# A change to a kernel

A Trainium2 kernel in raw Bass. Each change is traced through the code before it is run; then its result is given, and at the end why.

## The inputs

The reference program's inputs, by name, type and shape:

~~~text
x: float32 [16, 100, 512]
cond_1024: float32 [16, 512]
ctx_1024: float32 [16, 722, 512]
L0_xcond_W_mod: float32 [512, 3072]
L0_xcond_b_mod: float32 [3072]
L0_xcond_W_qkv: float32 [512, 1536]
L0_xcond_b_qkv: float32 [1536]
L0_xcond_W_proj: float32 [512, 512]
L0_xcond_b_proj: float32 [512]
L0_xcond_W_qc: float32 [512, 512]
L0_xcond_b_qc: float32 [512]
L0_xcond_W_kvc: float32 [512, 1024]
L0_xcond_b_kvc: float32 [1024]
L0_xcond_W_cproj: float32 [512, 512]
L0_xcond_b_cproj: float32 [512]
L0_xcond_W_mlp1: float32 [512, 2048]
L0_xcond_b_mlp1: float32 [2048]
L0_xcond_W_mlp2: float32 [2048, 512]
L0_xcond_b_mlp2: float32 [512]
~~~

## The kernel

This version passes the check below. Parts that the changes do not touch are left out, as marked.

~~~python
from contextlib import ExitStack
import concourse.bass as bass
from concourse import mybir
F32 = mybir.dt.float32
F32R = mybir.dt.float32r
I32 = mybir.dt.int32
ALU = mybir.AluOpType
ACT = mybir.ActivationFunctionType
AX = mybir.AxisListType
P = 128
B, N, D = 16, 100, 512
S = 722
NH, HD = 16, 32
MLP = 4 * D
FC = D // P
MC = MLP // P
GROUP_BATCHES = 4
GROUPS = B // GROUP_BATCHES
GT = GROUP_BATCHES * N
# ... lines 20 to 28 left out
for _name, _n in (("mod", 24), ("qk", 8), ("v", 4), ("proj", 4), ("qc", 4), ("kc", 4), ("vc", 4),
                  ("cproj", 4), ("mlp1", 16), ("mlp2", 4)):
    BIAS_OF[_name] = slice(_at, _at + _n)
# ... lines 32 to 42 left out
        before = base + SEED_STEPS + 3 * r
# ... lines 44 to 49 left out
def newton_rsqrt(pool, consts, sem, base, mean_var, var_eps, guess, work, neg_mean):
    def after(n):
        wait_apart(pool, consts, sem, base + n)
# ... lines 53 to 62 left out
def wait_apart(eng, consts, sem, value):
    if not isinstance(value, int):
        value = eng.snap(eng.to_reg(value))
    eng.wait_ge(consts, 48)
    eng.wait_ge(sem, value)
def product3(pe, out, lhs_hi, lhs_lo, rhs_hi, rhs_lo, chunks):
    for c in range(chunks):
        pe.matmul(out, lhs_hi(c), rhs_hi(c), start=(c == 0), stop=False)
        pe.matmul(out, lhs_hi(c), rhs_lo(c), start=False, stop=False)
        last = pe.matmul(out, lhs_lo(c), rhs_hi(c), start=False, stop=(c == chunks - 1))
    return last
class Shared:
    def __init__(self, nc, ctx):
        def sb(name, shape, dt=F32):
            return ctx.enter_context(nc.sbuf_tensor(name, shape, dt))
# ... lines 78 to 84 left out
        self.raw = sb("raw_weights", [P, 2, FC, 512])[:]
        self.consts = ctx.enter_context(nc.semaphore("consts"))
# ... lines 87 to 90 left out
def self_attention_stage(nc, sh, dram):
    GJ = GROUP_BATCHES
# ... lines 93 to 95 left out
    with ExitStack() as ctx:
        def sb(name, shape, dt=F32):
            return ctx.enter_context(nc.sbuf_tensor(name, shape, dt))
        def sem(name):
            return ctx.enter_context(nc.semaphore(name))
        bank = ctx.enter_context(nc.psum_tensor("bank1", [P, 8, 512], F32))
# ... lines 102 to 116 left out
        xm = sb("xm", [P, FC, GT])
# ... lines 118 to 128 left out
        a_hi = sb("a_hi", [P, FC, GT], F32R)
        a_lo = sb("a_lo", [P, FC, GT], F32R)
# ... lines 131 to 143 left out
        x_turned, xm_ready, x_split = sem("x_turned"), sem("xm_ready"), sem("x_split")
# ... lines 145 to 150 left out
        x1_turned, xn_back, xn_hi, xn_lo = (sem(n) for n in ("x1_turned", "xn_back", "xn_hi", "xn_lo"))
# ... lines 152 to 161 left out
        def groups(eng, front, body):
            front(0)
            with eng.Fori(0, GROUPS - 1) as g:
                body(g)
            body(GROUPS - 1, last=True)
        block = ctx.enter_context(nc.Block())
        @block.sync
        def _(sp):
            sp.dma_start(sh.bias, dram["bias_cols"]).then_inc(sh.consts, 16)
            sp.dma_start(sh.ident, dram["ident"]).then_inc(sh.consts, 16)
            sp.dma_start(sh.cond, dram["cond_t"]).then_inc(sh.consts, 16)
            def load_mod(m):
                if m >= 2:
                    sp.wait_ge(mod_mm, m - 1)
                sp.dma_start(sh.raw[:, m % 2], dram["w_mod"][:, :, m * 512:(m + 1) * 512]).then_inc(mod_landed[m % 2], 16)
            def load_weight(k):
                kind, q = chunks[k]
                raw, _, _ = weight(k)
                sp.dma_start(raw, dram["w_" + kind][:, :, q * 512:(q + 1) * 512]).then_inc(w_landed[k], 16)
# ... lines 181 to 187 left out
            for q in (1, 0):
                sp.wait_ge(mod_mm, 3 - q)
                sp.dma_start(sh.raw[:, q], dram["w_kvc"][:, :, q * 512:(q + 1) * 512]).then_inc(sh.kv_landed[q], 16)
            with sp.Fori(0, GROUPS) as g:
                wait_apart(sp, sh.consts, x1_stored, 16 * g)
                sp.wait_ge(x1_turned, GJ * g)
                sp.dma_start(xt[:], dram["x_t"][:, :, bass.ds(g * GT, GT)]).then_inc(xt_landed, 16)
                sp.wait_ge(x1_ready, FC * g + FC)
                sp.dma_start(dram["x1"][:, :, bass.ds(g * GT, GT)], xt[:]).then_inc(x1_stored, 16)
                sp.wait_ge(q_split, 2 * FC * g + 2 * FC)
                sp.dma_start(dram["q_hi"].rearrange("(f p) t -> p f t", p=P)[:, :, bass.ds(g * GT, GT)],
                             q_hi.bitcast(F32)).then_inc(q_stored, 16)
                sp.dma_start(dram["q_lo"].rearrange("(f p) t -> p f t", p=P)[:, :, bass.ds(g * GT, GT)],
                             q_lo.bitcast(F32)).then_inc(q_stored, 16)
            sp.wait_ge(x1_stored, 16 * GROUPS)
            sp.wait_ge(q_stored, 32 * GROUPS)
        @block.tensor
        def _(pe):
            def modulation(m):
# ... lines 207 to 209 left out
                for f in range(4):
                    for c in range(FC):
                        mm = pe.matmul(bank[:, m % 2, f * B:(f + 1) * B], sh.raw[:, m % 2, c, f * P:(f + 1) * P],
                                       sh.silu[:, c, :], start=(c == 0), stop=(c == FC - 1))
                mm.then_inc(mod_mm, 1)
            def turn_x(g, js, first=False):
                for j in js:
# ... lines 217 to 220 left out
                    if j >= 2:
                        pe.wait_ge(xm_ready, GJ * g + j - 1)
# ... lines 223 to 234 left out
            def body(g, last=False):
# ... lines 236 to 240 left out
                def product_qk(n):
# ... lines 242 to 245 left out
                    fs = slice(qk_tile(n) * P, (qk_tile(n) + 1) * P)
# ... lines 247 to 291 left out
                def project(c):
# ... lines 293 to 296 left out
                    for f in range(FC):
                        out, fs = bank[:, f, 0:GT], slice(f * P, (f + 1) * P)
                        pe.matmul(out, w_hi["proj"][:, c, fs], a_hi[:, c, :], start=(c == 0), stop=False)
                        pe.matmul(out, w_hi["proj"][:, c, fs], a_lo[:, c, :], start=False, stop=False)
                        mm = pe.matmul(out, w_lo["proj"][:, c, fs], a_hi[:, c, :], start=False, stop=(c == FC - 1))
# ... lines 302 to 304 left out
                pe.wait_ge(xm_ready, GJ * g + GJ)
# ... lines 306 to 330 left out
                if not last:
# ... lines 332 to 339 left out
                if not last:
                    turn_x(g + 1, (2, 3))
                for j in range(GJ):
# ... lines 343 to 350 left out
                    mm.then_inc(xn_back, 1)
                for f in range(FC):
                    if f == 0:
                        pe.wait_ge(xn_lo, GJ * g + GJ)
                    product3(pe, bank[:, f, 0:GT],
                             lambda c: w_hi["qc"][:, c, f * P:(f + 1) * P], lambda c: w_lo["qc"][:, c, f * P:(f + 1) * P],
                             lambda c: a_hi[:, c, :], lambda c: a_lo[:, c, :], FC).then_inc(q_mm, 1)
            groups(pe, front, body)
        @block.scalar
        def _(act):
            act.wait_ge(sh.consts, 48)
            act.activation(sh.silu, sh.cond, ACT.Silu).then_inc(silu_done, 1)
            def round_weights(ks):
                for k in ks:
                    raw, hi, _ = weight(k)
                    act.wait_ge(w_landed[k], 16)
                    act.activation(hi, raw, ACT.Copy).then_inc(w_hi_done, 1)
# ... lines 368 to 372 left out
            def modulate(g):
                for j in range(GJ):
# ... lines 375 to 378 left out
                    for f in range(FC):
                        last = act.activation(xm[:, f, j * N:(j + 1) * N], bank[:, 6 + j % 2, f * N:(f + 1) * N],
                                              ACT.Identity, bias=gp[:, f, j:j + 1], scale=gp[:, 4 + f, j:j + 1])
                    last.then_inc(xm_ready, 1)
            def body(g, last=False):
# ... lines 384 to 421 left out
                if not last:
                    modulate(g + 1)
                for j in range(GJ):
                    act.wait_ge(xn_back, GJ * g + j + 1)
                    act.activation(a_hi[:, :, j * N:(j + 1) * N],
# ... lines 427 to 434 left out
        def _(dve):
            dve.wait_ge(sh.consts, 48)
# ... lines 437 to 442 left out
            def split_weights(ks):
                for k in ks:
                    raw, hi, lo = weight(k)
                    dve.wait_ge(w_hi_done, k + 1)
                    dve.tensor_tensor(lo, raw, hi.bitcast(F32), ALU.subtract).then_inc(w_lo_done, 1)
# ... lines 448 to 450 left out
            def rstd_of_x(g):
                wait_apart(dve, sh.consts, st_a, GJ * g + GJ)
# ... lines 453 to 456 left out
            def normalise_x(g, js):
                dve.wait_ge(rstd_done_a, RSQRT_STEPS * g + RSQRT_STEPS)
                for j in js:
                    dve.tensor_scalar(x_tok[:, j, :], x_tok[:, j, :], mean_var_a[:, j, 0:1], rstd_a[:, j:j + 1],
                                      ALU.subtract, ALU.mult).then_inc(ln_a, 1)
            def split_x(g):
                for j in range(GJ):
                    sl = slice(j * N, (j + 1) * N)
                    dve.wait_ge(xm_ready, GJ * g + j + 1)
                    if j == 0:
                        dve.wait_ge(qk_mm, 2 * FC * g)
                    dve.tensor_copy(x_hi[:, :, sl], xm[:, :, sl]).then_inc(x_split, 1)
                    dve.wait_ge(x_split, 2 * GJ * g + 2 * j + 1)
                    dve.tensor_tensor(x_lo[:, :, sl], xm[:, :, sl], x_hi[:, :, sl].bitcast(F32),
                                      ALU.subtract).then_inc(x_split, 1)
# ... lines 472 to 488 left out
            def body(g, last=False):
# ... lines 490 to 492 left out
                def soften(u):
# ... lines 494 to 498 left out
                    dve.tensor_tensor(prob[u % 2][:].rearrange("p (b h) k -> p b h k", b=2), s,
                                      top[:, u % 2, :].rearrange("p (b h) -> p b h", b=2).unsqueeze(3).to_broadcast([N, 2, 4, N]),
                                      ALU.subtract).then_inc(sub_done, 1)
# ... lines 502 to 512 left out
                def split_att(f):
# ... lines 514 to 516 left out
                    dve.tensor_copy(a_hi[:, f, :], att_t[:]).then_inc(att_split, 1)
                    dve.wait_ge(att_split, 2 * FC * g + 2 * f + 1)
                    dve.tensor_tensor(a_lo[:, f, :], att_t[:], a_hi[:, f, :].bitcast(F32), ALU.subtract).then_inc(att_split, 1)
                for u in range(UNITS):
# ... lines 521 to 525 left out
                    if not last:
# ... lines 527 to 544 left out
                wait_apart(dve, sh.consts, st_b, GJ * g + GJ)
# ... lines 546 to 550 left out
                def lo_back(j):
                    sl = slice(j * N, (j + 1) * N)
                    dve.wait_ge(xn_hi, GJ * g + j + 1)
                    dve.tensor_tensor(a_lo[:, :, sl], bank[:, 4 + j % 2, 0:GT].rearrange("p (f t) -> p f t", f=FC),
                                      a_hi[:, :, sl].bitcast(F32), ALU.subtract).then_inc(xn_lo, 1)
                for j in range(GJ):
                    if j >= 2:
                        dve.wait_ge(xn_back, GJ * g + j - 1)
                    dve.tensor_scalar(xn[j % 2][:], bank[0:N, j, :], mean_var_b[:, j, 0:1], rstd_b[:, j:j + 1],
                                      ALU.subtract, ALU.mult).then_inc(ln_b, 1)
# ... lines 561 to 563 left out
                if not last:
                    split_x(g + 1)
                for f in range(FC):
# ... lines 567 to 569 left out
                    dve.tensor_tensor(q_lo[:, f, :], q32[f % 2][:], q_hi[:, f, :].bitcast(F32), ALU.subtract).then_inc(q_split, 1)
            groups(dve, front, body)
        @block.gpsimd
        def _(pool):
            pool.memset(v[:, :, :, HD:HD + 1], 1.0).then_inc(ones_set, 1)
            def load_x(g):
                pool.dma_start(x_tok[:], dram["x_tok"][:, bass.ds(g * GJ, GJ), :]).then_inc(x_landed, 16)
            def copy_modulation(g):
                pool.tensor_copy(gp[:], sh.mod[:, 0:8, bass.ds(g * GJ, GJ)]).then_inc(gp_ready, 1)
# ... lines 579 to 583 left out
            def body(g, last=False):
                wait_apart(pool, sh.consts, gated_done, FC * g)
                pool.tensor_copy(gate[:, 0:4, :], sh.mod[:, 8:12, bass.ds(g * GJ, GJ)]).then_inc(gate_ready, 1)
                pool.tensor_copy(gate[:, 4:8, :], sh.gate_bias[:, 0:4, bass.ds(g * GJ, GJ)]).then_inc(gate_ready, 1)
                if not last:
                    wait_apart(pool, sh.consts, x_turned, GJ * g + GJ)
                    load_x(g + 1)
                    wait_apart(pool, sh.consts, xm_ready, GJ * g + GJ)
                    copy_modulation(g + 1)
            groups(pool, front, body)
def cross_attention_stage(nc, sh, dram):
    TILES = [(t * P, min(P, S - t * P)) for t in range((S + P - 1) // P)]
    CT = len(TILES)
    HALF = S // 2
# ... lines 598 to 613 left out
    def done(seq, b, x):
        at = seq.index(x)
        if isinstance(b, int) and b < 0:
            return len([y for y in seq[:at + 1] if y not in OWN])
        if isinstance(b, int) and b == B - 1:
# ... lines 619 to 626 left out
    with ExitStack() as ctx:
        def sb(name, shape, dt=F32):
            return ctx.enter_context(nc.sbuf_tensor(name, shape, dt))
        def sem(name):
            return ctx.enter_context(nc.semaphore(name))
        bank = ctx.enter_context(nc.psum_tensor("bank2", [P, 8, 512], F32))
# ... lines 633 to 674 left out
        def steps(eng, step, modulation=None):
# ... lines 676 to 679 left out
            with eng.Fori(1, B - 2) as b:
                step(b)
            step(B - 2, last_ln=True)
            step(B - 1, last_ln=True, last=True)
        def own(b, last, x):
            if x in OWN:
                return not is_first(b)
            return not last
        def big_before(b, s, last):
            if s > 0:
                return [(b, x) for x in ENDS[s - 1] if x[0] != "T" and own(b, last, x)]
            return [] if is_first(b) else [(b - 1, x) for x in ENDS[NH - 1]]
        def turned_now(b, s, last):
            return [x for x in ENDS[s] if x[0] == "T" and own(b, last, x)]
        def is_first(b):
            return isinstance(b, int) and b < 0
        def is_int(b, n):
            return isinstance(b, int) and b == n
# ... lines 698 to 701 left out
        def _(sp):
            def load_ctx(m, t):
                at, n = TILES[t]
                sp.dma_start(c_raw[0:n, t, :], dram["ctx"][bass.ds(m, 1), at:at + n, :].rearrange("b s d -> (b s) d")
                             ).then_inc(ctx_landed[t], 16)
            def load_q(b, half):
                hs = slice(8 * half, 8 * half + 8)
                for i, name in enumerate(("q_hi", "q_hi", "q_lo")):
                    sp.dma_start(q_stack[i * HD:(i + 1) * HD, hs, :].bitcast(F32),
                                 dram[name].rearrange("(h d) t -> d h t", d=HD)[:, hs, bass.ds(b * N, N)]
                                 ).then_inc(q_landed[half], 16)
            def stack_k(f):
                for r in range(4):
                    rows = slice(r * HD, (r + 1) * HD)
# ... lines 716 to 718 left out
            def step(b, last_ln=False, last=False):
# ... lines 720 to 727 left out
                if not first:
                    wait_apart(sp, sh.consts, lo_done, splits_done(b, "K2b"))
# ... lines 730 to 734 left out
                    if not is_int(b, 0):
                        sp.wait_ge(att_ready, b)
                        sp.dma_start(dram["att"][:, bass.ds(b - 1, 1), :].rearrange("p b d -> p (b d)"), att[:]
                                     ).then_inc(att_stored, 16)
                if not last:
# ... lines 740 to 745 left out
            def load_modulation():
                sp.wait_ge(mod_mm, 1)
                sp.dma_start(sh.raw[:, 0], dram["w_mod"][:, :, 5 * 512:6 * 512]).then_inc(mod_landed[0], 16)
                sp.wait_ge(mod_mm, 2)
                sp.dma_start(sh.raw[:, 1], dram["w_cproj"]).then_inc(mod_landed[1], 16)
            for t in range(CT):
                load_ctx(0, t)
            for q in range(2):
                sp.wait_ge(w_lo_done, q + 1)
                sp.dma_start(sh.raw[:, q], dram["w_mod"][:, :, (3 + q) * 512:(4 + q) * 512]).then_inc(mod_landed[q], 16)
# ... lines 756 to 761 left out
        def _(pe):
            pe.wait_ge(w_lo_done, 2)
            pe.wait_ge(cleared, 3)
            def bank_freed(b, x):
                if x[0] == "T":
                    if x != "T0":
                        pe.wait_ge(lo_done, splits_done(b, f"T{int(x[1]) - 1}"))
                    elif not is_first(b) and not is_int(b, 0):
# ... lines 770 to 779 left out
            def piece(b, x):
# ... lines 781 to 787 left out
                elif x[0] == "V":
# ... lines 789 to 848 left out
            def step(b, last_ln=False, last=False):
                for s in range(NH):
                    if not is_first(b):
# ... lines 852 to 854 left out
                        elif not is_int(b, 0):
# ... lines 856 to 858 left out
                    for x in SLOTS[s]:
                        if own(b, last, x):
# ... lines 861 to 865 left out
                    elif s == 0 and not is_int(b, 0):
                        weigh(b - 1, 3)
            def modulation():
                for m in range(3):
# ... lines 870 to 872 left out
                    for f in range(4):
                        for c in range(FC):
                            mm = pe.matmul(bank[:, OUT + m % 2, f * B:(f + 1) * B], sh.raw[:, m % 2, c, f * P:(f + 1) * P],
# ... lines 876 to 883 left out
        def _(act):
            for q in range(2):
                act.wait_ge(sh.kv_landed[q], 16)
                act.activation(wkv_hi[:, :, q * 512:(q + 1) * 512], sh.raw[:, q], ACT.Copy).then_inc(w_hi_done, 1)
            def take(b, x):
# ... lines 889 to 894 left out
                elif x[0] == "V":
# ... lines 896 to 922 left out
            def step(b, last_ln=False, last=False):
                for s in range(NH):
                    for its_step, x in big_before(b, s, last):
                        take(its_step, x)
                    if not is_first(b):
                        if s >= 1:
                            copy_probs(b, s - 1)
                        elif not is_int(b, 0):
                            copy_probs(b - 1, NH - 1)
                    for x in turned_now(b, s, last):
# ... lines 933 to 939 left out
        def _(dve):
            for q in range(2):
                sl = slice(q * 512, (q + 1) * 512)
                dve.wait_ge(w_hi_done, q + 1)
                dve.tensor_tensor(wkv_lo[:, :, sl], sh.raw[:, q], wkv_hi[:, :, sl].bitcast(F32), ALU.subtract).then_inc(w_lo_done, 1)
# ... lines 945 to 949 left out
            def ln_seed(m):
                dve.wait_ge(st_done, CT * (m + 1))
                if not is_int(m, 0):
                    wait_apart(dve, sh.consts, ctx_normed, CT * m)
# ... lines 954 to 958 left out
            def take(b, x):
# ... lines 960 to 963 left out
                if x[0] == "T":
                    at, n = TILES[int(x[1])]
                    dve.tensor_tensor(c_lo[:, :, at:at + n], src.rearrange("p (c s) -> p c s", c=FC)[:, :, 0:n],
                                      c_hi[:, :, at:at + n].bitcast(F32), ALU.subtract).then_inc(lo_done, 1)
                else:
                    f, half = int(x[1]), "ab".index(x[2])
                    sl = slice(half * HALF, (half + 1) * HALF)
                    dve.scalar_tensor_tensor(out=k_lo[:, f % 2, sl], in0=src[:, half:half + HALF], scalar=sh.b("kc", f),
                                             in1=k_hi[:, f % 2, sl].bitcast(F32), op0=ALU.add, op1=ALU.subtract
# ... lines 973 to 982 left out
            def invert_totals(b, half):
                hs = slice(8 * half, 8 * half + 8)
# ... lines 985 to 997 left out
            def step(b, last_ln=False, last=False):
                for s in range(NH):
# ... lines 1000 to 1004 left out
                    for its_step, x in big_before(b, s, last):
                        take(its_step, x)
                    if not is_first(b):
                        if s >= 1:
                            copy_probs(b, s - 1)
                        elif again:
# ... lines 1011 to 1015 left out
                    for x in turned_now(b, s, last):
# ... lines 1017 to 1045 left out
        def _(pool):
# ... lines 1047 to 1049 left out
            def normalise_ctx(m):
                wait_apart(pool, sh.consts, seed_done, SEED_STEPS * (m + 1))
                newton_rsqrt(pool, sh.consts, newton_done, NEWTON_STEPS * m, mean_var[:], var_eps[:], rstd[:],
                             newton_work[:], neg_mean[:])
                pool.wait_ge(newton_done, NEWTON_STEPS * (m + 1))
                for t, (at, n) in enumerate(TILES):
                    if not is_int(m, 0):
                        wait_apart(pool, sh.consts, piece_mm, pieces_done(m - 2, f"T{t}"))
                    pool.tensor_scalar(c_norm[0:n, t, :], c_raw[0:n, t, :], neg_mean[0:n, t:t + 1], rstd[0:n, t:t + 1],
                                       ALU.add, ALU.mult).then_inc(ctx_normed, 1)
            def move_v(b, half):
                pool.wait_ge(v_copied, CT * (b + 1))
                if not is_int(b, 0):
                    wait_apart(pool, sh.consts, pv_mm, 4 * (b - 1) + 2 * half + 2)
                pool.tensor_copy(v_now[:, :, 256 * half:256 * half + 256], v_next[:, :, 256 * half:256 * half + 256]
                                 ).then_inc(v_moved[half], 1)
            def step(b, last_ln=False, last=False):
                if not is_first(b):
                    move_v(b, 1)
                if not last_ln:
                    normalise_ctx(b + 2)
                if not last:
                    move_v(b + 1, 0)
            normalise_ctx(0)
            steps(pool, step)
def mlp_stage(nc, sh, dram):
    GJ = GROUP_BATCHES
    PAIRS = GROUPS // 2
    HB = 2
    AHEAD = 4
    quarters = [("w_mlp1", q) for q in range(4)] + [("w_mlp2", q) for q in (3, 2, 1, 0)]
    with ExitStack() as ctx:
        def sb(name, shape, dt=F32):
            return ctx.enter_context(nc.sbuf_tensor(name, shape, dt))
        def sem(name):
            return ctx.enter_context(nc.semaphore(name))
        bank = ctx.enter_context(nc.psum_tensor("bank3", [P, 8, 512], F32))
        wc_hi, wc_lo = sb("wc_hi", [P, FC, D], F32R), sb("wc_lo", [P, FC, D], F32R)
        w1_hi = sb("w1_hi", [P, FC, MLP], F32R)
        with ExitStack() as place:
            w1_raw = place.enter_context(nc.sbuf_tensor("w1_raw", [P, FC, MLP], F32))
        w1_lo = sb("w1_lo", [P, FC, MLP], F32R)
        a_tok = [sb("a_tok", [N, GJ, D])[:]]
        a_hi, a_lo = [sb("a_hi3", [P, FC, GT], F32R)[:]], [sb("a_lo3", [P, FC, GT], F32R)[:]]
        xt, xm = [sb("xt3", [P, FC, GT])[:]], [sb("xm3", [P, FC, GT])[:]]
# ... lines 1095 to 1103 stand in the diff
        w2_hi = sb("w2_hi", [P, MC, D], F32R)
# ... lines 1105 to 1110 stand in the diff
        h_lo = [sb(f"h_lo{i}", [P, GT], F32R) for i in range(HB)]
        gp = sb("gp3", [P, 2, 8, GJ])
        gp2 = sb("gp3_gate", [P, 8, GJ])
        stats, mean_var = sb("stats3", [N, 2, GJ, 6]), sb("mean_var3", [N, 2, GJ, 2])
        var_eps, half_bits = sb("var_eps3", [N, 2, GJ]), sb("half_bits3", [N, 2, GJ], I32)
        rstd, newton_work = sb("rstd3", [N, 2, GJ]), sb("newton_work3", [N, GJ])
        w1_landed = [sem(f"w1_landed{i}") for i in range(2)]
        w2_landed = [sem(f"w2_landed{i}") for i in range(4)]
        w_hi_done, w_lo_done, c_hi_done, c_split, gp_ready = (
            sem(n) for n in ("w_hi_done3", "w_lo_done3", "c_hi_done3", "c_split", "gp_ready3"))
        a_landed, x1_landed = ([sem(f"{n}{i}") for i in range(2)] for n in ("a_landed", "x1_landed"))
        x2_stored, xm_stored = ([sem(f"{n}{i}") for i in range(2)] for n in ("x2_stored", "xm_stored"))
# ... lines 1123 to 1129 stand in the diff
        gp2_ready = sem("gp2_ready")
        def quarter(k):
            name, q = quarters[k]
            if name == "w_mlp1":
                return (w[:, :, q * 512:(q + 1) * 512] for w in (w1_raw, w1_hi, w1_lo))
            return (w[:, 4 * q:4 * q + 4, :] for w in (w2_raw, w2_hi, w2_lo))
        block = ctx.enter_context(nc.Block())
        @block.sync
        def _(sp):
            def load_quarter(k):
                name, q = quarters[k]
                raw, _, _ = quarter(k)
                if name == "w_mlp1":
                    if k >= 2:
                        sp.wait_ge(w_hi_done, k - 1)
                    sp.dma_start(raw, dram[name][:, :, q * 512:(q + 1) * 512]
                                 ).then_inc(w1_landed[k % 2], 16)
                else:
# ... lines 1148 to 1162 stand in the diff
                    sp.wait_ge(xn_back, GJ * (g - 1))
                sp.dma_start(a_tok[i], dram["att"][:, g * GJ:(g + 1) * GJ, :]).then_inc(a_landed[i], 16)
                if i == 1:
                    for s in (g - 1, g):
                        if g >= 2:
                            sp.wait_ge(x2_stored[s % 2], 16)
                        sp.dma_start(xt[s % 2], dram["x1"][:, :, s * GT:(s + 1) * GT]).then_inc(x1_landed[s % 2], 16)
                    if g == 1:
                        for k in range(4):
# ... lines 1172 to 1185 stand in the diff
                sp.dma_start(xt[0], dram["x2"][:, :, g * GT:(g + 1) * GT]).then_inc(x2_landed, 16)
                sp.wait_ge(y_ready, FC * g + FC)
                sp.dma_start(dram["out"][:, :, g * GT:(g + 1) * GT], xt[0]).then_inc(out_stored, 16)
            sp.wait_ge(out_stored, 16 * GROUPS)
        @block.tensor
        def _(pe):
            pe.wait_ge(c_split, 1)
            with pe.Fori(0, PAIRS) as p:
                for i in range(2):
                    g = 2 * p + i
                    for j in range(GJ):
                        if j == 0:
                            pe.wait_ge(a_landed[i], 16 * p + 16)
                            pe.wait_ge(normed, 2 * GJ * p)
                            pe.wait_ge(xm_ready, 2 * GJ * p)
                        if j >= 2:
                            pe.wait_ge(a_added, GJ * g + j - 1)
                        for f in range(FC):
                            mm = pe.transpose(bank[:, 4 * i + j % 2, f * N:(f + 1) * N], a_tok[i][:, j, f * P:(f + 1) * P],
                                              sh.ident[0:N, 0:N])
                        mm.then_inc(a_turned, 1)
                for i in range(2):
                    g = 2 * p + i
                    for f in range(FC):
                        if f == 0:
                            pe.wait_ge(a_split, 2 * GJ * g + 2 * GJ)
                            pe.wait_ge(a_added, GJ * g + GJ)
                        product3(pe, bank[:, 4 * i + f, 0:GT],
                                 lambda c: wc_hi[:, c, f * P:(f + 1) * P], lambda c: wc_lo[:, c, f * P:(f + 1) * P],
                                 lambda c: a_hi[i][:, c, :], lambda c: a_lo[i][:, c, :], FC).then_inc(c_mm, 1)
                for i in range(2):
                    g = 2 * p + i
                    for j in range(GJ):
                        if j == 0:
                            pe.wait_ge(x2_ready, FC * g + FC)
                        for f in range(FC):
                            mm = pe.transpose(bank[0:N, 4 * i + j, f * P:(f + 1) * P], xt[i][:, f, j * N:(j + 1) * N], sh.ident)
                        mm.then_inc(x2_turned, 1)
                for i in range(2):
                    g = 2 * p + i
                    for j in range(GJ):
                        pe.wait_ge(normed, GJ * g + max(j + 1, 4))
                        if j >= 2:
                            pe.wait_ge(xm_ready, GJ * g + j - 1)
                        for f in range(FC):
                            mm = pe.transpose(bank[:, 4 * i + 2 + j % 2, f * N:(f + 1) * N], a_tok[i][:, j, f * P:(f + 1) * P],
                                              sh.ident[0:N, 0:N])
                        mm.then_inc(xn_back, 1)
            pe.wait_ge(w_lo_done, 4)
            pe.wait_ge(normed, GJ * GROUPS)
            pe.wait_ge(xm_ready, GJ * GROUPS)
            with pe.Fori(0, PAIRS) as p:
                for i in range(2):
# ... lines 1239 to 1245 stand in the diff
                        product3(pe, bank[:, 4 + c % 4, 0:GT],
                                 lambda k: w1_hi[:, k, c * P:(c + 1) * P], lambda k: w1_lo[:, k, c * P:(c + 1) * P],
                                 lambda k: m_hi[i][:, k, :], lambda k: m_lo[i][:, k, :], FC).then_inc(h_mm, 1)
                    def output(c):
                        pe.wait_ge(h_split, 2 * MC * g + 2 * c + 2)
                        if c == 0:
                            pe.wait_ge(w_lo_done, len(quarters))
                            pe.wait_ge(gated_done, FC * g)
                        for f in range(FC):
                            out = bank[:, f, 0:GT]
                            fs = slice(f * P, (f + 1) * P)
                            pe.matmul(out, w2_hi[:, c, fs], h_hi[c % HB][:], start=(c == 0), stop=False)
                            pe.matmul(out, w2_lo[:, c, fs], h_hi[c % HB][:], start=False, stop=False)
                            mm = pe.matmul(out, w2_hi[:, c, fs], h_lo[c % HB][:], start=False, stop=(c == MC - 1))
                        mm.then_inc(y_mm, 1)
                    for c in range(AHEAD):
                        hidden(c)
                    for c in range(MC):
                        output(c)
                        if c + AHEAD < MC:
                            hidden(c + AHEAD)
        @block.scalar
        def _(act):
            act.activation(wc_hi[:], sh.raw[:, 1], ACT.Copy).then_inc(c_hi_done, 1)
            with act.Fori(0, PAIRS) as p:
                for i in range(2):
                    g = 2 * p + i
# ... lines 1273 to 1279 stand in the diff
                        last.then_inc(a_added, 1)
                for q in range(2):
                    qs = bass.ds((2 * p + q) * 512, 512)
                    act.wait_ge(w1_landed[q], 16 * p + 16)
                    act.activation(w1_hi[:, :, qs], w1_raw[:, :, qs], ACT.Copy).then_inc(w_hi_done, 1)
                for i in range(2):
                    g = 2 * p + i
                    for j in range(GJ):
                        act.wait_ge(xn_back, GJ * g + j + 1)
                        if j == 0:
                            act.wait_ge(gp_ready, 2 * p + 2)
                            act.wait_ge(a_split, 2 * GJ * (g + 1))
                        for f in range(FC):
                            last = act.activation(xm[i][:, f, j * N:(j + 1) * N], bank[:, 4 * i + 2 + j % 2, f * N:(f + 1) * N],
                                                  ACT.Identity, bias=gp[:, i, f, j:j + 1], scale=gp[:, i, 4 + f, j:j + 1])
                        last.then_inc(xm_ready, 1)
# ... lines 1296 to 1305 stand in the diff
                    for c in range(MC):
                        act.wait_ge(h_mm, MC * g + c + 1)
                        if c >= HB:
                            act.wait_ge(h_split, 2 * MC * g + 2 * (c - HB) + 2)
                        elif c == 0:
                            act.wait_ge(h_split, 2 * MC * g)
                        act.activation(hidden_raw[:, c % HB, :], bank[:, 4 + c % 4, 0:GT], ACT.Gelu_apprx_tanh,
                                       bias=sh.b("mlp1", c)).then_inc(gelu_done, 1)
                    act.wait_ge(y_mm, MC * g + MC)
                    act.wait_ge(gp2_ready, 2 * g + 2)
                    for f in range(FC):
                        act.wait_ge(y_ready, FC * g + (f - 1 if f >= 2 else 0))
                        for j in range(GJ):
                            last = act.activation(gated[:, f % 2, j * N:(j + 1) * N], bank[:, f, j * N:(j + 1) * N],
                                                  ACT.Identity, bias=gp2[:, 4 + f, j:j + 1], scale=gp2[:, f, j:j + 1])
                        last.then_inc(gated_done, 1)
        @block.vector
        def _(dve):
            dve.wait_ge(c_hi_done, 1)
            dve.tensor_tensor(wc_lo[:], sh.raw[:, 1], wc_hi[:].bitcast(F32), ALU.subtract).then_inc(c_split, 1)
            with dve.Fori(0, PAIRS) as p:
                for i in range(2):
                    g = 2 * p + i
                    for j in range(GJ):
# ... lines 1330 to 1336 stand in the diff
                                          ALU.subtract).then_inc(a_split, 1)
                for i in range(2):
                    g = 2 * p + i
                    for f in range(FC):
                        dve.wait_ge(c_mm, FC * g + f + 1)
                        if f == 0:
                            dve.wait_ge(x1_landed[i], 16 * p + 16)
                        dve.scalar_tensor_tensor(out=xt[i][:, f, :], in0=bank[:, 4 * i + f, 0:GT], scalar=sh.b("cproj", f),
                                                 in1=xt[i][:, f, :], op0=ALU.add, op1=ALU.add).then_inc(x2_ready, 1)
                for i in range(2):
                    g = 2 * p + i
                    for j in range(GJ):
                        dve.wait_ge(x2_turned, GJ * g + j + 1)
                        dve.bn_stats(stats[:, i, j, :], bank[0:N, 4 * i + j, :]).then_inc(st_done, 1)
                    wait_apart(dve, sh.consts, st_done, GJ * g + GJ)
                    for j in range(GJ):
                        dve.bn_aggr(mean_var[:, i, j, :], stats[:, i, j, :]).then_inc(mv_done, 1)
# ... lines 1354 to 1361 stand in the diff
                        dve.tensor_scalar(a_tok[i][:, j, :], bank[0:N, 4 * i + j, :], mean_var[:, i, j, 0:1], rstd[:, i, j:j + 1],
                                          ALU.subtract, ALU.mult).then_inc(normed, 1)
                for q in range(2):
                    qs = bass.ds((2 * p + q) * 512, 512)
# ... lines 1366 to 1386 stand in the diff
                        dve.wait_ge(gelu_done, MC * g + c + 1)
                        if c >= HB:
                            dve.wait_ge(y_mm, MC * g + c - HB + 1)
                        elif c == 0:
                            dve.wait_ge(y_mm, MC * g)
                        dve.tensor_copy(h_hi[c % HB][:], hidden_raw[:, c % HB, :]).then_inc(h_split, 1)
# ... lines 1393 to 1403 stand in the diff
                wait_apart(pool, sh.consts, xm_ready, 2 * GJ * p)
                for i in range(2):
                    pool.tensor_copy(gp[:, i], sh.mod[:, 12:20, bass.ds((2 * p + i) * GJ, GJ)]).then_inc(gp_ready, 1)
                for i in range(2):
                    g = 2 * p + i
                    wait_apart(pool, sh.consts, x2_ready, FC * g + FC)
# ... lines 1410 to 1418 stand in the diff
                pool.tensor_copy(gp2[:, 4:8, :], sh.gate_bias[:, 4:8, bass.ds(g * GJ, GJ)]).then_inc(gp2_ready, 1)
def build(nc, x_tok, x_t, ctx_tok, cond_t, bias_cols, ident, w_mod, w_qkv, w_proj, w_qc, w_kvc, w_cproj, w_mlp1, w_mlp2, out):
    dram = {"x_tok": x_tok, "x_t": x_t, "ctx": ctx_tok, "cond_t": cond_t, "bias_cols": bias_cols, "ident": ident,
            "w_mod": w_mod, "w_qkv": w_qkv, "w_proj": w_proj, "w_qc": w_qc, "w_kvc": w_kvc, "w_cproj": w_cproj,
            "w_mlp1": w_mlp1, "w_mlp2": w_mlp2, "out": out}
    dram["x1"] = nc.dram_tensor("scratch_x1", (P, FC, B * N), F32, kind="Internal").ap()
# ... lines 1425 to 1431 stand in the diff
        self_attention_stage(nc, sh, dram)
        cross_attention_stage(nc, sh, dram)
        mlp_stage(nc, sh, dram)
_INS = ["x_tok", "x_t", "ctx_tok", "cond_t", "bias_cols", "ident", "w_mod", "w_qkv", "w_proj", "w_qc", "w_kvc",
        "w_cproj", "w_mlp1", "w_mlp2"]
def kernel(x, cond_1024, ctx_1024, L0_xcond_W_mod, L0_xcond_b_mod, L0_xcond_W_qkv, L0_xcond_b_qkv,
           L0_xcond_W_proj, L0_xcond_b_proj, L0_xcond_W_qc, L0_xcond_b_qc, L0_xcond_W_kvc, L0_xcond_b_kvc,
           L0_xcond_W_cproj, L0_xcond_b_cproj, L0_xcond_W_mlp1, L0_xcond_b_mlp1, L0_xcond_W_mlp2,
           L0_xcond_b_mlp2):
    import numpy as _np
    import concourse.bacc as _bacc
    from concourse import mybir as _mybir
    from concourse.bass_utils import run_bass_kernel_spmd as _run
    def chunked(w):
        return _np.ascontiguousarray(_np.asarray(w).reshape(-1, 128, w.shape[1]).transpose(1, 0, 2))
    x = _np.asarray(x)
    biases = [L0_xcond_b_mod, L0_xcond_b_qkv, L0_xcond_b_proj, L0_xcond_b_qc, L0_xcond_b_kvc,
              L0_xcond_b_cproj, L0_xcond_b_mlp1, L0_xcond_b_mlp2]
    laid = {
        "x_tok": _np.ascontiguousarray(x.transpose(1, 0, 2)),
        "x_t": chunked(x.reshape(-1, x.shape[2]).T),
        "ctx_tok": _np.ascontiguousarray(ctx_1024),
        "cond_t": chunked(_np.asarray(cond_1024).T),
        "bias_cols": _np.ascontiguousarray(_np.concatenate([_np.asarray(b) for b in biases]).reshape(-1, 128).T),
        "ident": _np.eye(128, dtype=_np.float32),
        "w_mod": chunked(L0_xcond_W_mod), "w_qkv": chunked(L0_xcond_W_qkv), "w_proj": chunked(L0_xcond_W_proj),
        "w_qc": chunked(L0_xcond_W_qc), "w_kvc": chunked(L0_xcond_W_kvc), "w_cproj": chunked(L0_xcond_W_cproj),
        "w_mlp1": chunked(L0_xcond_W_mlp1), "w_mlp2": chunked(L0_xcond_W_mlp2),
    }
    nc = _bacc.Bacc("TRN2", target_bir_lowering=False, num_devices=1)
    arrays, args = {}, []
    for name in _INS:
        a = laid[name]
        arrays[f"in_{name}_dram"] = a
        args.append(nc.dram_tensor(f"in_{name}_dram", a.shape, _mybir.dt.from_np(a.dtype), kind="ExternalInput").ap())
    args.append(nc.dram_tensor("out_0_dram", (P, FC, B * N), _mybir.dt.float32, kind="ExternalOutput").ap())
    build(nc, *args)
    r = _run(nc, [arrays], core_ids=[0])
    got = _np.asarray(r.results[0]["out_0_dram"])
    return _np.ascontiguousarray(got.transpose(2, 1, 0).reshape(B, N, D))
~~~

## The check

Each version is built for the chip and then run in the instruction-level simulator with its race detector on. The run must end, and the outputs must be finite and agree with the reference within bounds. A version can fail by a data race, a semaphore race, a deadlock, NaN or inf, wrong values, a read of memory that it has not written, or a refusal by the build. The simulator fills memory that was never written with NaN and refuses most reads of bytes that still belong to an earlier tile.

## Change 1, to the kernel above

~~~diff
--- before.py
+++ after.py
@@ -1095,9 +1095,9 @@
         with ExitStack() as place:
             def early(name, shape, dt=F32):
                 return place.enter_context(nc.sbuf_tensor(name, shape, dt))[:]
+            xm.append(early("xm3_1", [P, FC, GT]))
             a_tok.append(early("a_tok_1", [N, GJ, D]))
             xt.append(early("xt3_1", [P, FC, GT]))
-            xm.append(early("xm3_1", [P, FC, GT]))
             early("gap", [P, MC * D - GJ * D - 2 * FC * GT])
             a_hi.append(early("a_hi3_1", [P, FC, GT], F32R))
             a_lo.append(early("a_lo3_1", [P, FC, GT], F32R))
@@ -1105,6 +1105,7 @@
         with ExitStack() as place:
             w2_raw = place.enter_context(nc.sbuf_tensor("w2_raw", [P, MC, D], F32))
         w2_lo = sb("w2_lo", [P, MC, D], F32R)
+        m_raw = [sh.raw[:, i, :, 0:GT] for i in range(2)]
         m_hi, m_lo = [wc_hi[:, :, 0:GT], a_hi[0]], [wc_lo[:, :, 0:GT], a_lo[0]]
         hidden_raw, gated = xm[0][:, 0:HB, :], xm[0][:, HB:FC, :]
         h_hi = [sb(f"h_hi{i}", [P, GT], F32R) for i in range(HB)]
@@ -1123,7 +1124,7 @@
         a_added = sem("a_added")
         a_turned, a_split, c_mm, x2_ready, x2_turned = (sem(n) for n in ("a_turned", "a_split", "c_mm", "x2_ready", "x2_turned"))
         st_done, mv_done, rstd_done, normed = (sem(n) for n in ("st_done3", "mv_done3", "rstd_done3", "normed3"))
-        xn_back, xm_ready, xm_split = sem("xn_back3"), sem("xm_ready3"), sem("xm_split3")
+        xn_back, xm_ready, m_split = sem("xn_back3"), sem("xm_ready3"), sem("m_split")
         m_landed, x2_landed, out_stored = [sem(f"m_landed{i}") for i in range(2)], sem("x2_landed"), sem("out_stored")
         h_mm, gelu_done, h_split, y_mm, gated_done, y_ready = (
             sem(n) for n in ("h_mm", "gelu_done", "h_split", "y_mm", "gated_done3", "y_ready"))
@@ -1148,15 +1149,15 @@
                     sp.dma_start(raw, dram[name][:, 4 * q:4 * q + 4, :]).then_inc(w2_landed[k - 4], 16)
             def load_mlp_input(g):
                 if g >= 2:
-                    sp.wait_ge(h_mm, MC * (g - 1))
-                elif g == 1:
-                    sp.wait_ge(xm_stored[0], 32 * PAIRS)
-                    sp.wait_ge(xm_stored[1], 32 * PAIRS)
+                    sp.wait_ge(m_split, 2 * FC * (g - 1))
                 else:
+                    sp.wait_ge(xm_stored[g], 16)
+                    sp.wait_ge(c_split, 1)
+                if g == 3:
+                    sp.wait_ge(xm_stored[1], 32)
+                elif g == 2:
                     sp.wait_ge(xm_stored[0], 32)
-                    sp.wait_ge(c_mm, FC * GROUPS)
-                sp.dma_start(m_hi[g % 2].bitcast(F32), dram["xm_hi"][:, :, g * GT:(g + 1) * GT]).then_inc(m_landed[g % 2], 16)
-                sp.dma_start(m_lo[g % 2].bitcast(F32), dram["xm_lo"][:, :, g * GT:(g + 1) * GT]).then_inc(m_landed[g % 2], 16)
+                sp.dma_start(m_raw[g % 2], dram["xm"][:, :, g * GT:(g + 1) * GT]).then_inc(m_landed[g % 2], 16)
             for g in range(GROUPS):
                 i = g % 2
                 if g >= 2:
@@ -1172,14 +1173,15 @@
                             load_quarter(k)
             load_quarter(4)
             load_quarter(5)
+            sp.wait_ge(c_mm, FC * GROUPS)
             load_mlp_input(0)
-            sp.wait_ge(xm_stored[1], 32 * PAIRS)
+            load_mlp_input(1)
             load_quarter(6)
             load_quarter(7)
             for i in range(2):
                 sp.wait_ge(x2_stored[i], 16 * PAIRS)
             for g in range(GROUPS):
-                if g + 1 < GROUPS:
+                if 2 <= g + 1 < GROUPS:
                     load_mlp_input(g + 1)
                 if g >= 1:
                     sp.wait_ge(out_stored, 16 * g)
@@ -1239,7 +1241,7 @@
                     g = 2 * p + i
                     def hidden(c):
                         if c == 0:
-                            pe.wait_ge(m_landed[i], 32 * p + 32)
+                            pe.wait_ge(m_split, 2 * FC * (g + 1))
                             pe.wait_ge(gelu_done, MC * g)
                         if c >= 4:
                             pe.wait_ge(gelu_done, MC * g + c - 3)
@@ -1273,7 +1275,7 @@
                     for j in range(GJ):
                         act.wait_ge(a_turned, GJ * g + j + 1)
                         if j == 0:
-                            act.wait_ge(xm_split, 4 * GJ * p)
+                            act.wait_ge(xm_stored[i], 16 * p)
                         for f in range(FC):
                             last = act.activation(xm[i][:, f, j * N:(j + 1) * N], bank[:, 4 * i + j % 2, f * N:(f + 1) * N],
                                                   ACT.Identity, bias=sh.b("vc", f))
@@ -1296,10 +1298,12 @@
             for k in range(4, 8):
                 act.wait_ge(w2_landed[k - 4], 16)
                 if k == 5:
-                    act.wait_ge(xm_split, 2 * GJ * GROUPS)
                     act.wait_ge(x2_stored[1], 16 * PAIRS)
+                if k == 7:
+                    act.wait_ge(xm_stored[1], 16 * PAIRS)
                 raw, hi, _ = quarter(k)
                 act.activation(hi, raw, ACT.Copy).then_inc(w_hi_done, 1)
+            act.wait_ge(xm_stored[0], 16 * PAIRS)
             with act.Fori(0, PAIRS) as p:
                 for i in range(2):
                     g = 2 * p + i
@@ -1330,7 +1334,7 @@
                         sl = slice(j * N, (j + 1) * N)
                         dve.wait_ge(a_added, GJ * g + j + 1)
                         if j == 0:
-                            dve.wait_ge(xm_stored[i], 32 * p)
+                            dve.wait_ge(c_mm, 2 * FC * p)
                         dve.tensor_copy(a_hi[i][:, :, sl], xm[i][:, :, sl]).then_inc(a_split, 1)
                         dve.wait_ge(a_split, 2 * GJ * g + 2 * j + 1)
                         dve.tensor_tensor(a_lo[i][:, :, sl], xm[i][:, :, sl], a_hi[i][:, :, sl].bitcast(F32),
@@ -1354,8 +1358,6 @@
                     dve.wait_ge(mv_done, GJ * g + GJ)
                     rsqrt(dve, rstd_done, RSQRT_STEPS * g, mean_var[:, i], var_eps[:, i], half_bits[:, i], rstd[:, i],
                           newton_work[:])
-                for i in range(2):
-                    g = 2 * p + i
                     dve.wait_ge(rstd_done, RSQRT_STEPS * g + RSQRT_STEPS)
                     for j in range(GJ):
                         dve.wait_ge(a_turned, GJ * g + GJ)
@@ -1366,21 +1368,23 @@
                     dve.wait_ge(w_hi_done, 2 * p + q + 1)
                     dve.tensor_tensor(w1_lo[:, :, qs], w1_raw[:, :, qs], w1_hi[:, :, qs].bitcast(F32),
                                       ALU.subtract).then_inc(w_lo_done, 1)
-                for i in range(2):
-                    g = 2 * p + i
-                    for j in range(GJ):
-                        sl = slice(j * N, (j + 1) * N)
-                        dve.wait_ge(xm_ready, GJ * g + j + 1)
-                        dve.wait_ge(c_mm, FC * g + FC)
-                        dve.tensor_copy(a_hi[i][:, :, sl], xm[i][:, :, sl]).then_inc(xm_split, 1)
-                        dve.wait_ge(xm_split, 2 * GJ * g + 2 * j + 1)
-                        dve.tensor_tensor(a_lo[i][:, :, sl], xm[i][:, :, sl], a_hi[i][:, :, sl].bitcast(F32),
-                                          ALU.subtract).then_inc(xm_split, 1)
+            def split_input(g, i, loads):
+                for f in range(FC):
+                    if f == 0:
+                        dve.wait_ge(m_landed[i], 16 * loads)
+                        if not (isinstance(g, int) and g == 0):
+                            dve.wait_ge(h_mm, MC * (g - 1))
+                    dve.tensor_copy(m_hi[i][:, f, :], m_raw[i][:, f, :]).then_inc(m_split, 1)
+                    dve.wait_ge(m_split, 2 * FC * g + 2 * f + 1)
+                    dve.tensor_tensor(m_lo[i][:, f, :], m_raw[i][:, f, :], m_hi[i][:, f, :].bitcast(F32),
+                                      ALU.subtract).then_inc(m_split, 1)
+            dve.wait_ge(c_mm, FC * GROUPS)
+            split_input(0, 0, 1)
             for k in range(4, 8):
                 raw, hi, lo = quarter(k)
                 dve.wait_ge(w_hi_done, k + 1)
                 dve.tensor_tensor(lo, raw, hi.bitcast(F32), ALU.subtract).then_inc(w_lo_done, 1)
-            with dve.Fori(0, PAIRS) as p:
+            def mlp_pair(p, last=False):
                 for i in range(2):
                     g = 2 * p + i
                     for c in range(MC):
@@ -1393,11 +1397,16 @@
                         dve.wait_ge(h_split, 2 * MC * g + 2 * c + 1)
                         dve.tensor_tensor(h_lo[c % HB][:], hidden_raw[:, c % HB, :], h_hi[c % HB][:].bitcast(F32),
                                           ALU.subtract).then_inc(h_split, 1)
+                        if c == MC // 2 and not (last and i == 1):
+                            split_input(g + 1, (i + 1) % 2, p + 1 + i)
                     for f in range(FC):
                         if f == 0:
                             dve.wait_ge(x2_landed, 16 * g + 16)
                         dve.wait_ge(gated_done, FC * g + f + 1)
                         dve.tensor_tensor(xt[0][:, f, :], xt[0][:, f, :], gated[:, f % 2, :], ALU.add).then_inc(y_ready, 1)
+            with dve.Fori(0, PAIRS - 1) as p:
+                mlp_pair(p)
+            mlp_pair(PAIRS - 1, last=True)
         @block.gpsimd
         def _(pool):
             with pool.Fori(0, PAIRS) as p:
@@ -1410,9 +1419,8 @@
                     pool.dma_start(dram["x2"][:, :, bass.ds(g * GT, GT)], xt[i]).then_inc(x2_stored[i], 16)
                 for i in range(2):
                     g = 2 * p + i
-                    wait_apart(pool, sh.consts, xm_split, 2 * GJ * g + 2 * GJ)
-                    pool.dma_start(dram["xm_hi"][:, :, bass.ds(g * GT, GT)], a_hi[i].bitcast(F32)).then_inc(xm_stored[i], 16)
-                    pool.dma_start(dram["xm_lo"][:, :, bass.ds(g * GT, GT)], a_lo[i].bitcast(F32)).then_inc(xm_stored[i], 16)
+                    wait_apart(pool, sh.consts, xm_ready, GJ * g + GJ)
+                    pool.dma_start(dram["xm"][:, :, bass.ds(g * GT, GT)], xm[i]).then_inc(xm_stored[i], 16)
             with pool.Fori(0, GROUPS) as g:
                 wait_apart(pool, sh.consts, gated_done, FC * g)
                 pool.tensor_copy(gp2[:, 0:4, :], sh.mod[:, 20:24, bass.ds(g * GJ, GJ)]).then_inc(gp2_ready, 1)
@@ -1425,7 +1433,7 @@
     dram["q_hi"] = nc.dram_tensor("scratch_q_hi", (D, B * N), F32, kind="Internal").ap()
     dram["q_lo"] = nc.dram_tensor("scratch_q_lo", (D, B * N), F32, kind="Internal").ap()
     dram["att"] = nc.dram_tensor("scratch_att", (N, B, D), F32, kind="Internal").ap()
-    for name in ("x2", "xm_hi", "xm_lo"):
+    for name in ("x2", "xm"):
         dram[name] = nc.dram_tensor("scratch_" + name, (P, FC, B * N), F32, kind="Internal").ap()
     with ExitStack() as ctx:
         sh = Shared(nc, ctx)
~~~

### Trace

1. The hunks, in order.
 - Overlay order becomes `xm3_1`, `a_tok_1`, `xt3_1`, `gap`, `a_hi3_1`, `a_lo3_1`.
 - New `m_raw`, two views of `sh.raw`. `xm_split` becomes `m_split`.
 - SP: `load_mlp_input` loads one fp32 tensor under new waits, and input 1 is loaded early.
 - PE: `hidden` waits on `m_split`.
 - ACT: xm is guarded by `xm_stored[i]`; the waits at k = 5, k = 7 and before the MLP loop change.
 - DVE: the a_hi guard becomes `c_mm`; rsqrt and normalise loops merge; the xm split block goes; `split_input` and `mlp_pair` are new.
 - Pool: one store of `xm[i]` per group. DRAM: `xm` replaces `xm_hi` and `xm_lo`.

2. Overlay offsets, in fp32 elements per partition. `xm3_1` is 0..1600, `a_tok_1` 1600..3648, `xt3_1` 3648..5248. The gap is 8192-2048-3200 = 2944, ending at 8192. `a_hi3_1` is 8192..9792 and `a_lo3_1` 9792..11392. `w2_hi` is 0..8192; `w2_raw` and `w2_lo` share 8192..16384. The total is unchanged.

3. Does an ACT write to `w2_hi` hit live data?
 - k=4 (q=3) writes 6144..8192, all gap.
 - k=5 (q=2) writes 4096..6144, touching `xt[1]`. ACT waits `x2_stored[1]` at 16*PAIRS = 32, the second store. PE's transposes of `xt[1]` are older than the last `xn_back`, which ACT has waited for at 16.
 - k=6 (q=1) writes 2048..4096: `a_tok[1]` and the head of `xt[1]`. The last reader of `a_tok[1]` is the `xn_back` transpose, also waited for.
 - k=7 (q=0) writes 0..2048: `xm[1]` and part of `a_tok[1]`. The last reader of `xm[1]` is the pool store, closed by `act.wait_ge(xm_stored[1], 16 * PAIRS)`.

4. Raw quarters. k=4 and 5 land at 12288..16384, beyond 11392. k=6 and 7 land on `a_hi[1]` and `a_lo[1]`. The old guard was the xm_hi/xm_lo store; now nobody stores those buffers, and their last reader is product3. `sp.wait_ge(c_mm, FC * GROUPS)` = 16 stands before both. Closed.

5. `m_raw[1]` is `sh.raw[:, 1]`, which holds w_cproj and is read by ACT into `wc_hi` and by DVE into `wc_lo`. DVE waits `c_hi_done` before the subtract that raises `c_split`, and SP waits `c_split` 1. `m_raw[0]` was last read by PE in the previous stage's modulation, in an earlier block; its first overwrite also follows all 16 `c_mm` increments, which come from PE in this block. Slices are 400 of 512 columns, in bounds. Closed.

6. `m_hi[0]`/`m_lo[0]` are `wc_hi`/`wc_lo`; `m_hi[1]`/`m_lo[1]` are `a_hi[0]`/`a_lo[0]`. DVE writes them instead of a DMA. Before group 0, `dve.wait_ge(c_mm, FC * GROUPS)` means every product3 has finished, so both pairs are dead. Group 1 waits `h_mm` at 0, which is enough because of that c_mm wait. Group 2 waits `h_mm` 16, the end of group 0's hidden products; group 3 waits 32. From then on `hidden` on PE and DVE's own subtract are the only readers of these buffers. Closed.

7. Counts of `m_split`: 8 per group. Group g, chunk f: the copy brings it to 8g+2f+1, DVE waits for exactly that, and the subtract brings 8g+2f+2. PE waits 8(g+1): 8, 16, 24, 32. The copy's destination is F32R, as in the other splits, and both subtract inputs start at partition 0.

8. Load counts. `split_input(0, 0, 1)` waits `m_landed[0]` 16. p=0, i=0 gives group 1, buffer 1, loads 1: 16. p=0, i=1 gives group 2, buffer 0, loads 2: 32. p=1, i=0 gives group 3, buffer 1, loads 2: 32. p=1, i=1 is skipped by `last`. SP issues load 2 only after `m_split` 8, so DVE has passed its wait at 16 and has read `m_raw[0]`. Load 3 follows `m_split` 16. No two loads on one semaphore overlap.

9. Can the new middle splits deadlock? DVE in group 1 at c=8 needs load 2. SP issues it at g=1, after `y_ready` 4, which DVE raises at the end of group 0. Its waits `m_split` 8 and `xm_stored[0]` 32 are already behind. Load 3 is issued at g=2 after `y_ready` 8, before group 2 needs it at c=8. The `h_mm` waits look one group back from the group DVE is serving. Group 1's load is issued before quarters 6 and 7. Group 0's split precedes the w2 splits on DVE, but load 0 waits only on `c_mm`, `xm_stored[0]` 16 and `c_split`, none behind a w2 split. No cycle.

10. `xm_stored` counts: 16 per store, two stores per semaphore. SP waits 16 for groups 0 and 1, then 32 for 2 and 3. Could the second store's partial increments help meet 16? The second store waits `xm_ready` GJ*g+GJ, 12 for g=2. ACT writes that xm only after `act.wait_ge(xm_stored[i], 16 * p)` with p=1. So the first store is complete before the second is issued, and 16 can only mean the first. The Trainium skill warns about two DMAs in flight sharing a semaphore; here they never are.

11. xm reuse. In pair 1 ACT overwrites `xm[i]` at the a_added step; its pair 0 readers are the DVE split (waited for by `a_split` before the modulated write) and the pool store (the 16*p wait). `hidden_raw` and `gated` lie in `xm[0]`; `act.wait_ge(xm_stored[0], 16 * PAIRS)` precedes the first Gelu write. Pool's store waits `xm_ready` 4(g+1), so it reads the modulated data, not a_added's.

12. `a_hi[i]` at pair p: DVE waits `c_mm` 2*FC*p, 8 at p=1, all of pair 0's products. Besides PE and DVE itself, nothing reads it now, since the xm_hi store is gone. The removed DVE waits on `xm_ready` gave PE no bank protection: PE itself waits `xm_ready` 2*GJ*p at the head of a pair, and again for 16 before the MLP loop.

13. Merged normalise loop. For i=0 DVE reads banks 0..3, then raises `normed` to 4. PE may now write banks 2 and 3 for group 0 while DVE is on group 1; do they collide? Group 1's statistics and normalise use banks 4..7. PE writes 6 and 7 only after `normed` 8. ACT reads 2 and 3 after `xn_back`. No shared bank. `newton_work` is shared by both rsqrt calls, but `rstd_done` for group g is now waited for in full before the next. The inside of `rsqrt` is left out, and its call is unchanged.

14. `dve.Fori(0, PAIRS - 1)` runs once with p=0, then `mlp_pair(1)` with Python integers: g = 2, 3. `x2_landed`, `gelu_done`, `h_split` and `y_mm` values continue without a gap. DRAM `xm` has the shape of the old scratch tensors and is read only behind `xm_stored`; no printed line still uses `xm_split`, `xm_hi` or `xm_lo`.

15. No fault stands. The riskiest new access is the write of the split input over `wc_hi` and `a_hi[0]`, closed by `dve.wait_ge(c_mm, FC * GROUPS)` and later by the `h_mm` wait. Next is the w2_hi write over `xm[1]` at k=7, closed by `xm_stored[1]` 32. The forecast is a pass, with a small remainder for the omitted rsqrt lines.

Verdict before the run: it passes the check (chance of passing: 88 in 100).

### Result

The version failed with a data race.

~~~text
RaceCondition: Single-core race (core 0)
WRITE(xt3) without proper synchronization with prior op READ(xt3) which is PE instruction #9121, but this WRITE is only synchronized with PE instructions through #9120. The current op is SDMA packets on HWDGE queue of SP (qSPDynamicHW) engines 0,1,2,3,4,5,6,7,8,9,10,11,12,13,14,15 (#1027 on engine 0).
Prior Instruction I-7127 :  PE Matmult wait:S[x2_ready]>=R[PE_tmp_7019] out=[dt.float32@bank3_set:[[4096, 100], [1, 128]]] in=[dt.float32@identity_set:[[128, 128], [1, 128]], dt.float32@xt3_set:[[1600, 128], [1, 100]]] start_tensor_calc=True stop_tensor_calc=True is_transpose=True tile_size=(128, 128) tile_position=(0, 0) 
Current Instruction I-6920 :  SP DMACopy wait:S[x2_stored1]>=32 out=[dt.float32@xt3_set:[[1600, 128], [400, 4], [1, 400]]] in=[dt.float32@scratch_x2_set:[[1600, 512], [1, 1], [1, 400]]] queue=qSPDynamicHW mode=Copy oob_is_err=True cce_op=AluOpType.bypass single_packet=False ant_dge_precooked=False  update:S[x2_landed]+=16
~~~

## Trying a fix

The message sets PE instruction #9121, a transpose reading `xt[0]` behind `x2_ready`, against SP's load of `dram["x2"]` into `xt[0]`. SP is ordered with PE only through #9120, which fits its wait for `c_mm` at 16: the product3 calls precede the transposes. `x2_stored` at 32 follows `x2_ready`, so the Pool store and these transposes may run side by side. Before the change, `sp.wait_ge(xm_stored[1], 32 * PAIRS)` reached back through `xm_split`, `xm_ready` and `xn_back` to every transpose. Its removal, together with that of the waits for 64 in `load_mlp_input(1)`, set the race off: inputs 0 and 1 need only 16, from pair 0. A repair must order the first x2 load after PE's last read of `xt[0]`. `x2_turned` counts exactly those transposes, so waiting there keeps the early input loads.

~~~diff
--- before.py
+++ after.py
@@ -1181,4 +1181,5 @@
             for i in range(2):
                 sp.wait_ge(x2_stored[i], 16 * PAIRS)
+            sp.wait_ge(x2_turned, GJ * GROUPS)
             for g in range(GROUPS):
                 if 2 <= g + 1 < GROUPS:
~~~

`x2_turned` rises four times per group, so 16 stands after every transpose of both `xt` buffers, and the first x2 load follows it. Later loads follow on the same queue's issuer. No cycle arises: those transposes need only `x2_ready`, whose inputs are loaded earlier. The quarters are covered by `c_mm`, and `m_raw` by `c_split` and `m_split`. No space changes. The remaining risk is another ordering that the removed waits gave, hidden by this first race. Chance of passing: 88 in 100.

The patched version passed the check.

The run confirms that the wait for `x2_turned` at 16 closes the reported race and that no further fault shows in this check; the patched version was not run on a chip. The patch cures the fault. The last reads of `xt[0]` are group 2's, so 12 would do: at 16 the first x2 load also waits for group 3's transposes of `xt[1]`, which it need not do. The early input loads stay.

## Why change 1 failed

A DMA that overwrites a buffer must be ordered after every engine's last read of it, and beside its own read a completed store orders an engine's reads only if the store itself was ordered after them. The passing kernel had this order three times: from SP's wait for `xm_stored[1]` at 32*PAIRS = 64, and from the two waits in `load_mlp_input(1)` at g = 0, for `xm_stored[0]` and `xm_stored[1]` at 64. The change removed all three. The missing order is real on a chip too: a load that came early would feed group 0's data to group 2's LayerNorm. How often timing would expose it was not run.

The trace in hindsight. No step visited the x2 load into `xt[0]`. Step 3 asked the question only for `xt[1]`, where ACT's `xn_back` wait covers the transposes. Step 4 met the removed wait and took it as a guard of "`a_hi[1]` and `a_lo[1]`" only, replacing it by `c_mm` 16. Step 9 listed some of SP's remaining waits and tested them only for deadlock.

The printed code showed the gap. In the failing version only DVE waits for `x2_turned`, and nothing SP still waits for before the last loop follows pair 1's transposes. With `2 <= g + 1 < GROUPS`, g = 0 no longer calls `load_mlp_input(1)` either; that call, now made earlier, waits for `xm_stored[1]` only at 16, the store of pair 0.

The x1 reload of the same buffers at g = 3 still follows `sp.wait_ge(xn_back, GJ * (g - 1))`, there 8 and so after pair 0's transposes, which shows what kind of order was needed.

Step 15's "No fault stands" is false.

To carry over. When a change removes or weakens a wait on an issuing queue, list every later DMA on that queue that relied on it, and for each overwritten buffer find a remaining wait that follows its last reader. A completed store of a buffer does not order another engine's reads of it, unless the store itself was ordered after those reads.
